# A change to a kernel

A Trainium2 kernel in raw Bass. Each change is traced through the code before it is run; then its result is given, and at the end why.

## The inputs

From the reference program:

~~~python
kernel_name = 'mk_seq_postln_d1_jaxref_r8_74b03e'
~~~

The reference program's inputs, by name, type and shape:

~~~text
L0_attn_x: float32 [8, 1024, 128]
L0_attn_Wq: float32 [128, 128]
L0_attn_bq: float32 [128]
L0_attn_Wk1: float32 [128, 128]
L0_attn_bk1: float32 [128]
L0_attn_Wk2: float32 [128, 128]
L0_attn_bk2: float32 [128]
L0_attn_Wv1: float32 [128, 128]
L0_attn_bv1: float32 [128]
L0_attn_Wv2: float32 [128, 128]
L0_attn_bv2: float32 [128]
L0_attn_g1: float32 [16]
L0_attn_g2: float32 [16]
L0_attn_g3: float32 [16]
L0_attn_g4: float32 [16]
L0_attn_ln_g: float32 [128]
L0_attn_ln_b: float32 [128]
L0_attn_Wo: float32 [128, 128]
L0_attn_bo: float32 [128]
L0_ffn_router_w: float32 [8, 128]
L0_ffn_router_b: float32 [8]
L0_ffn_w1: float32 [8, 128, 512]
L0_ffn_b1: float32 [8, 512]
L0_ffn_w2: float32 [8, 512, 128]
L0_ffn_b2: float32 [8, 128]
L0_ffn_gamma: float32 [128]
L0_ffn_beta: float32 [128]
~~~

## The kernel

This version passes the check below. Parts that the changes do not touch are left out, as marked.

~~~python
from contextlib import ExitStack
import concourse.bass as bass
from concourse import mybir
BATCHES, SEQ, C, HEADS, FF = 8, 1024, 128, 16, 512
HEAD = C // HEADS
EPS = 1e-5
TILE = 128
SEQ_TILES = SEQ // TILE
TILES = 4
GROUP = TILES * TILE
SEQ_GROUPS = SEQ // GROUP
GROUPS = BATCHES * SEQ_GROUPS
FCH = FF // 128
XW = C + 2
PERIOD = 4
def build(nc, x, Wq, bq, Wk1, bk1, Wk2, bk2, Wv1, bv1, Wv2, bv2, g1, g2, g3, g4, ln_g, ln_b, Wo, bo,
          w1, b1, w2, b2, gamma, beta, out):
    f32 = mybir.dt.float32
    f32r = mybir.dt.float32r
    ALU = mybir.AluOpType
    ACT = mybir.ActivationFunctionType
    x_v = x.rearrange("b (p t) c -> b p t c", t=SEQ_TILES)
    out_v = out.rearrange("b (p t) c -> b p t c", t=SEQ_TILES)
    ctx = ExitStack()
    with ctx:
        def sb(name, shape, dt=f32):
            return ctx.enter_context(nc.sbuf_tensor(name, shape, dt))
        def bank(name):
            return ctx.enter_context(nc.psum_tensor(name, [128, 512], f32))
        def sem(name):
            return ctx.enter_context(nc.semaphore(name))
        ident = sb("ident", [128, 128])
        ones = sb("ones", [128, 128])
        center = sb("center", [128, 128])
        inv_c = sb("inv_c", [128, 1])
        head_mask = sb("head_mask", [128, 128])
        w_raw = sb("w_raw", [128, 6, 128])
        AqT = sb("AqT", [128, XW])
        A_kv = sb("A_kv", [128, 5, 128])
        WoT = sb("WoT", [128, 128])
        Wog = sb("Wog", [128, 128])
        bv_rows = sb("bv_rows", [128, 3, 128])
# ... lines 43 to 46 left out
        lnb_wide = sb("lnb_wide", [128, 128])
        bo_rows = sb("bo_rows", [128, 128])
        u_rows = sb("u_rows", [128, 128])
# ... lines 50 to 59 left out
        X = [sb(f"X{i}", [128, SEQ_TILES, XW]) for i in range(2)]
# ... lines 61 to 68 left out
        M_half = sb("M_half", [128, 128])
        M_sb = sb("M_sb", [128, 128])
        PT_sb = sb("PT_sb", [128, XW])
        P_sb = sb("P_sb", [128, XW])
        xT = sb("xT", [128, GROUP])
        zT = sb("zT", [128, GROUP])
        zT_sq = sb("zT_sq", [128, GROUP])
        xu = [sb(f"xu{i}", [128, TILES, C]) for i in range(2)]
        std1 = sb("std1", [128, TILES])
        rstd1 = sb("rstd1", [128, TILES])
        y1 = sb("y1", [128, TILES, C])
        st2 = sb("st2", [128, TILES // 2, 6])
        std2 = sb("std2", [128, TILES])
        rstd2 = sb("rstd2", [128, TILES])
        x1 = sb("x1", [128, TILES, C])
# ... lines 84 to 94 left out
        y3 = sb("y3", [128, TILES, C])
        st4 = sb("st4", [128, TILES // 2, 6])
        std4 = sb("std4", [128, TILES])
        rstd4 = sb("rstd4", [128, TILES])
        res = [sb(f"res{i}", [128, TILES, C]) for i in range(2)]
        turn_ps = bank("turn_ps")
        z_ps = bank("z_ps")
        y_ps = bank("y_ps")
        up_ps = [bank("up_ps0"), bank("up_ps1"), bank("up_ps2")]
        down_ps = bank("down_ps")
        prep_ps = bank("prep_ps")
        var_ps = z_ps[:, 0:TILES]
        kv_ps = turn_ps[:, :].rearrange("p (j c) -> p j c", c=128)
        kv_loaded = sem("kv_loaded")
        bv_loaded = sem("bv_loaded")
# ... lines 110 to 122 left out
        A_ready = sem("A_ready")
        nbv_ready = sem("nbv_ready")
        u_done = sem("u_done")
        masks_ready = sem("masks_ready")
        u_ready = sem("u_ready")
        gram_done = sem("gram_done")
        ev_done = sem("ev_done")
        s_done = sem("s_done")
        pt_done = sem("pt_done")
        p_done = sem("p_done")
        xT_done = sem("xT_done")
        z_done = sem("z_done")
        var_done = sem("var_done")
        y_done = sem("y_done")
        x1T_done = sem("x1T_done")
        up_done = sem("up_done")
        down_done = sem("down_done")
        G_out = sem("G_out")
        PT_out = sem("PT_out")
        P_out = sem("P_out")
        xT_out = sem("xT_out")
        z_out = sem("z_out")
        std1_out = sem("std1_out")
        std2_out = sem("std2_out")
        std3_out = sem("std3_out")
        std4_out = sem("std4_out")
        x1hi_out = sem("x1hi_out")
        relu_out = sem("relu_out")
        EV_out = sem("EV_out")
        S_out = sem("S_out")
        w1_split = sem("w1_split")
        x1lo_out = sem("x1lo_out")
        r1_out = sem("r1_out")
        y1_out = sem("y1_out")
        st2_out = sem("st2_out")
        r2_out = sem("r2_out")
        x1_out = sem("x1_out")
        y2_out = sem("y2_out")
        st3_out = sem("st3_out")
        r3_out = sem("r3_out")
        y2n_out = sem("y2n_out")
        st4_out = sem("st4_out")
        r4_out = sem("r4_out")
        res_out = sem("res_out")
        xu_out = sem("xu_out")
        sq_out = sem("sq_out")
        m_step = sem("m_step")
        M_out = sem("M_out")
        x1b2_out = sem("x1b2_out")
        x1beta_out = sem("x1beta_out")
        y2g_out = sem("y2g_out")
        y3_out = sem("y3_out")
        def wait(eng, s, value):
            if isinstance(value, int) and value <= 0:
                return
            eng.wait_ge(s, value)
        def two(stats, k):
            return stats[:, :, k:6:3]
        def pairs(t, i):
            return t[:, 2 * i:2 * i + 2, :].rearrange("p t c -> p c t")
        def column(v):
            return v.rearrange("(p o) -> p o", o=1)
        def spread(v):
            return v.rearrange("(o c) -> o c", o=1).to_broadcast([128, C])
        def rows(t, n=TILES):
            return t.unsqueeze(1).to_broadcast([128, n, 128])
        def prepare(eng, b1_):
            wait(eng, S_out, b1_)
            wait(eng, pt_done, b1_ - 1)
            k = (b1_ - 1) * 4
            eng.tensor_tensor(gv[:, :, :], V_sb[:, :, :], gmask[:, 0:2, :], ALU.mult).then_inc(m_step, 1)
            eng.tensor_tensor(S12[:, :], S_sb[:, 0, :], S_sb[:, 1, :], ALU.mult).then_inc(m_step, 1)
            wait(eng, m_step, k + 2)
            eng.tensor_tensor(T_sb[:, :, :], S_sb[:, :, :], gv[:, :, :], ALU.mult).then_inc(m_step, 1)
            eng.tensor_tensor(S12g[:, :, :], rows(S12[:, :], 2), gmask[:, 2:4, :], ALU.mult).then_inc(m_step, 1)
            wait(eng, m_step, k + 4)
            eng.tensor_tensor(M_half[:, :], T_sb[:, 0, :], T_sb[:, 1, :], ALU.add).then_inc(M_out, 1)
            wait(eng, M_out, b1_ * 2 - 1)
            eng.tensor_tensor(M_sb[:, :], M_half[:, :], S12g[:, 0, :], ALU.add).then_inc(M_out, 1)
        class Step:
            def __init__(self, c, i=None):
                self.c, self.i = c, i
                self.s = c % PERIOD
                self.n = c if i is None else i * PERIOD + c
                def has(k):
                    return i is not None or 0 <= c + k < GROUPS
                self.cur, self.prev, self.prev2 = has(0), has(-1), has(-2)
                self.nxt, self.nxt2 = has(1), has(2)
                self.prep = c % 2 == 0 and has(2)
                self.gram = c % 2 == 1 and has(3)
            def seq(self, k):
                q = (self.c + k) // SEQ_GROUPS
                return q if self.i is None else self.i * (PERIOD // SEQ_GROUPS) + q
            def slot(self, k):
                return ((self.s + k) // SEQ_GROUPS) % 2
            def loads(self, k):
                q = (self.c + k) // PERIOD + 1
                return 16 * q if self.i is None else (self.i + q) * 16
        def run_steps(eng, body):
            first, loops = 2, (GROUPS - 5) // PERIOD
            for c in range(-2, first):
                body(Step(c))
            with eng.Fori(0, loops) as i:
                for c in range(first, first + PERIOD):
                    body(Step(c, i))
            for c in range(first + loops * PERIOD, GROUPS + 2):
                body(Step(c))
        ATTN_ROWS = 16 * (4 + 1)
        FFN_ROWS = 16 * 6
        block = ctx.enter_context(nc.Block())
        @block.sync
        def _(sp):
            def load_x(b, slot):
                sp.dma_start(X[slot][:, :, 0:C], x_v[b, :, :, :]).then_inc(x_loaded[slot], 16)
# ... lines 237 to 248 left out
            def store(b):
                for g in range(SEQ_GROUPS):
                    wait(sp, res_out, b * SEQ_GROUPS + (g + 1))
                    o = (out_v[b, :, :, :] if isinstance(b, int) else
                         out_v[bass.ds(b, 1), :, :, :].rearrange("o p t c -> (o p) t c"))
                    sp.dma_start(o[:, g * TILES:(g + 1) * TILES, :], res[g][:, :, :]).then_inc(res_free[g], 16)
            def reload(b, slot):
                wait(sp, xu_out, b * SEQ_GROUPS + SEQ_GROUPS)
                wait(sp, xT_done, b * SEQ_GROUPS + SEQ_GROUPS)
                sp.dma_start(X[slot][:, :, 0:C],
                             x_v[b + 2, :, :, :] if isinstance(b, int) else
                             x_v[bass.ds(b + 2, 1), :, :, :].rearrange("o p t c -> (o p) t c")
                             ).then_inc(x_loaded[slot], 16)
# ... lines 262 to 270 left out
            for g in range(SEQ_GROUPS):
                sp.wait_ge(res_free[g], 16 * (BATCHES + 1))
        @block.gpsimd
        def _(pool):
            pool.memset(ident[:, :], 0.0).then_inc(const_set, 1)
            pool.memset(head_mask[:, :], 1.0).then_inc(const_set, 1)
            pool.wait_ge(const_set, 1)
            pool.affine_select(out=ident[:, :], in_=ident[:, :], compare_op=ALU.not_equal, fill=1.0, base=0,
                               pattern=[[-1, 128]], channel_multiplier=1).then_inc(consts, 1)
            for i in range(2):
                pool.memset(X[i][:, :, C:C + 1], 1.0)
                pool.memset(X[i][:, :, C + 1:XW], 0.0)
            pool.memset(ones[:, :], 1.0)
            pool.memset(center[:, :], -1.0 / C)
            pool.memset(inv_c[:, :], 1.0 / C)
            pool.memset(eps_col[:, :], EPS)
            pool.memset(AqT[:, C + 1:XW], 0.0).then_inc(consts, 1)
            pool.wait_ge(const_set, 2)
            blocks = head_mask[:, :].rearrange("p (h j) -> p h j", j=HEAD)
# ... lines 290 to 294 left out
            for i, g in enumerate((g1, g3, g4, g2)):
                pool.dma_start(gcols[:, i:i + 1],
                               g.rearrange("(h o) -> h o", o=1).to_broadcast([HEADS, HEAD])).then_inc(attn_rows, 16)
            pool.dma_start(AqT[:, C:C + 1], column(bq)).then_inc(attn_rows, 16)
            for dst, v in ((b2_rows, b2[0, :]), (beta_rows, beta), (gamma_rows, gamma)):
# ... lines 300 to 305 left out
            def body(st):
                n, s = st.n, st.s
                if st.prep and st.c != -2:
                    prepare(pool, st.seq(2) + 1)
                if st.prev and st.c != GROUPS:
                    wait(pool, y2n_out, n)
                    pool.tensor_tensor(y2g[:, :, :], y2n[:, :, :], rows(gamma_rows[:, :]), ALU.mult).then_inc(y2g_out, 1)
                    wait(pool, y2g_out, n)
                    wait(pool, x1beta_out, n)
                    wait(pool, res_out, n - 1)
                    pool.tensor_tensor(y3[:, :, :], y2g[:, :, :], x1beta[(s - 1) % 2][:, :, :], ALU.add).then_inc(y3_out, 1)
                if st.nxt2:
                    m = n + 2
                    slot, g = st.slot(2), s % 2
                    wait(pool, x_loaded[slot], st.loads(2))
                    if st.c == -2:
                        pool.wait_ge(u_ready, 1)
                    wait(pool, y1_out, m - 1)
                    pool.tensor_tensor(xu[s % 2][:, :, :], X[slot][:, g * TILES:(g + 1) * TILES, 0:C],
                                       rows(u_rows[:, :]), ALU.add).then_inc(xu_out, 1)
                if st.nxt:
                    m = n + 1
                    wait(pool, x1_out, m + 1)
                    if st.c == -1:
                        pool.wait_ge(ffn_rows, FFN_ROWS)
                    wait(pool, y2_out, m - 1)
                    pool.tensor_tensor(x1b2[(s + 1) % 2][:, :, :], x1[:, :, :], rows(b2_rows[:, :]), ALU.add).then_inc(x1b2_out, 1)
                    wait(pool, y3_out, m - 1)
                    pool.tensor_tensor(x1beta[(s + 1) % 2][:, :, :], x1[:, :, :], rows(beta_rows[:, :]), ALU.add).then_inc(x1beta_out, 1)
            run_steps(pool, body)
        @block.scalar
        def _(act):
            for dst, v in ((cols[:, 2:3], column(ln_g)), (cols[:, 3:4], column(ln_b)), (bo_rows[:, :], spread(bo))):
                act.dma_start(dst, v).then_inc(ln_loaded, 16)
            act.wait_ge(consts, 2)
            act.activation(warm[:, :], eps_col[:, :], ACT.Sqrt)
            def output_weights():
                act.wait_ge(consts, 2)
                act.wait_ge(ln_loaded, 16 * 3)
                act.activation(lnb_wide[:, :], ones[:, :], ACT.Copy, scale=cols[:, 3:4]).then_inc(lnb_ready, 1)
                act.wait_ge(o_turned, 1)
                act.activation(WoT[:, :], down_ps[:, 0:128], ACT.Copy).then_inc(WoT_ready, 1)
                act.activation(Wog[:, :], down_ps[:, 0:128], ACT.Copy, scale=cols[:, 2:3]).then_inc(WoT_ready, 1)
            def std(src, dst, done, scale):
                act.activation(dst[:, :], src, ACT.Sqrt, bias=eps_col[:, :], scale=scale).then_inc(done, 1)
            def relu(st, k):
                n = st.n
                wait(act, up_done, n * FCH + (k + 1))
                act.activation(hT[:, k, :], up_ps[k % 3][:, :], ACT.Relu, bias=b1_sb[:, k:k + 1]).then_inc(relu_out, 1)
            def body(st):
                n, s = st.n, st.s
                if st.c == -2:
                    act.wait_ge(gram_done, 1)
                    act.activation(G_sb[:, :], prep_ps[:, 0:XW], ACT.Copy).then_inc(G_out, 1)
                    output_weights()
                if st.nxt:
                    m = n + 1
                    wait(act, z_done, m + 1)
                    wait(act, var_done, m)
                    act.activation(zT_sq[:, :], z_ps[:, :], ACT.Square, bias=P_sb[:, C:C + 1]).then_inc(sq_out, 1)
                    wait(act, y_done, m)
                    act.activation(zT[:, :], z_ps[:, :], ACT.Identity, bias=P_sb[:, C:C + 1]).then_inc(z_out, 1)
                if st.cur:
                    if st.c == 0:
                        act.wait_ge(ffn_rows, FFN_ROWS)
                    relu(st, 0)
                if st.prev:
                    wait(act, st3_out, n)
                    std(two(st3, 2), std3, std3_out, 1.0 / C)
                if st.cur:
                    relu(st, 1)
                    relu(st, 2)
                    relu(st, 3)
                if st.nxt:
                    wait(act, var_done, n + 2)
                    wait(act, r1_out, n + 1)
                    std(var_ps, std1, std1_out, 1.0)
                if st.nxt2:
                    m = n + 2
                    wait(act, xT_done, m + 1)
                    wait(act, z_done, m)
                    act.activation(xT[:, :], turn_ps[:, :], ACT.Copy).then_inc(xT_out, 1)
                if st.prep:
                    b = st.seq(2)
                    wait(act, pt_done, b + 1)
                    wait(act, p_done, b)
                    act.activation(PT_sb[:, :], prep_ps[:, 0:XW], ACT.Copy).then_inc(PT_out, 1)
                if st.nxt:
                    wait(act, st2_out, n + 2)
                    wait(act, r2_out, n + 1)
                    std(two(st2, 2), std2, std2_out, 1.0 / C)
                if st.prep:
                    b = st.seq(2)
                    wait(act, p_done, b + 1)
                    wait(act, z_done, b * 2)
                    act.activation(P_sb[:, 0:C + 1], prep_ps[:, 0:C + 1], ACT.Copy).then_inc(P_out, 1)
                if st.gram:
                    b = st.seq(3)
                    wait(act, gram_done, b + 1)
                    wait(act, ev_done, b)
                    wait(act, EV_out, b)
                    act.activation(G_sb[:, :], prep_ps[:, 0:XW], ACT.Copy).then_inc(G_out, 1)
                if st.nxt:
                    m = n + 1
                    wait(act, x1T_done, m + 1)
                    wait(act, up_done, m * FCH)
                    wait(act, x1lo_out, m)
                    act.activation(x1T_hi[:, :], turn_ps[:, :], ACT.Copy).then_inc(x1hi_out, 1)
                if st.prev:
                    wait(act, st4_out, n)
# ... lines 416 to 418 left out
        def _(dve):
            dve.wait_ge(consts, 1)
            dve.wait_ge(kv_turned, 1)
            dve.tensor_tensor(A_kv[:, 0:2, :], kv_ps[:, 0:2, :], rows(ident[:, :], 2), ALU.add)
            dve.tensor_tensor(A_kv[:, 2, :], kv_ps[:, 0, :], ident[:, :], ALU.add)
            dve.tensor_tensor(A_kv[:, 3:5, :], kv_ps[:, 2:4, :], rows(ident[:, :], 2), ALU.add).then_inc(A_ready, 1)
            dve.wait_ge(consts, 3)
            dve.tensor_tensor(center[:, :], center[:, :], ident[:, :], ALU.add)
            dve.wait_ge(bv_loaded, 16 * 3)
            dve.tensor_scalar(nbv_rows[:, :, :], bv_rows[:, 1:3, :], float(SEQ), None, ALU.mult).then_inc(nbv_ready, 1)
            def factors():
                dve.wait_ge(attn_rows, ATTN_ROWS)
                for i in range(4):
                    dve.tensor_scalar(gmask[:, i, :], head_mask[:, :], gcols[:, i:i + 1], 1.0 / (SEQ * SEQ), ALU.mult, ALU.mult)
                dve.wait_ge(qo_loaded, 16 * 2)
                dve.tensor_tensor(AqT[:, 0:C], w_raw[:, 5, :], ident[:, :], ALU.add).then_inc(masks_ready, 1)
            def u_row():
                dve.wait_ge(u_done, 1)
                dve.wait_ge(ln_loaded, 16 * 3)
                dve.tensor_tensor(u_rows[:, :], y_ps[:, 0:C], bo_rows[:, :], ALU.add).then_inc(u_ready, 1)
            def stats(t, st, done):
                for i in range(TILES // 2):
                    last = dve.bn_stats(st[:, i, :], pairs(t, i))
                last.then_inc(done, 1)
            def normalize(dst, src, st, rstd, done):
                for t in range(TILES):
                    last = dve.tensor_scalar(dst[:, t, :], src[:, t, :], st[:, t // 2, 3 * (t % 2) + 1:3 * (t % 2) + 2],
                                             rstd[:, t:t + 1], ALU.subtract, ALU.mult)
                last.then_inc(done, 1)
            def body(st):
                n, s = st.n, st.s
                if st.prep:
                    b = st.seq(2)
                    if st.c == -2:
                        dve.wait_ge(nbv_ready, 1)
                    wait(dve, ev_done, b + 1)
                    wait(dve, s_done, b)
# ... lines 456 to 460 left out
                    dve.tensor_tensor(V_sb[:, :, :].rearrange("p j c -> p (j c)"), prep_ps[:, 256:512],
                                      nbv_rows[:, :, :].rearrange("p j c -> p (j c)"), ALU.add).then_inc(EV_out, 1)
                if st.prev:
                    wait(dve, down_done, n)
                    wait(dve, x1b2_out, n)
                    dve.tensor_tensor(y2[:, :, :], down_ps[:, :].rearrange("p (t c) -> p t c", c=C),
                                      x1b2[(s - 1) % 2][:, :, :], ALU.add).then_inc(y2_out, 1)
                    wait(dve, y2_out, n)
                    stats(y2, st3, st3_out)
                if st.prep:
# ... lines 471 to 475 left out
                    for j in range(2):
                        last = dve.scalar_tensor_tensor(out=S_sb[:, j, :], in0=V_sb[:, 1 - j, :],
                                                        scalar=cols[:, j:j + 1],
                                                        in1=prep_ps[:, j * 128:(j + 1) * 128],
                                                        op0=ALU.mult, op1=ALU.add)
                    last.then_inc(S_out, 1)
                if st.c == -2:
                    factors()
                    u_row()
                if st.c == -1:
                    dve.wait_ge(ffn_rows, FFN_ROWS)
                    dve.tensor_copy(w1_hi[:, :], w1_sb[:, :]).then_inc(w1_split, 1)
                    dve.wait_ge(w1_split, 1)
                    dve.tensor_tensor(w1_lo[:, :], w1_sb[:, :], w1_hi[:, :].bitcast(f32), ALU.subtract).then_inc(w1_split, 1)
                if st.prev:
                    wait(dve, std3_out, n)
                    dve.reciprocal(rstd3[:, :], std3[:, :]).then_inc(r3_out, 1)
                    wait(dve, r3_out, n)
                    normalize(y2n, y2, st3, rstd3, y2n_out)
                if st.prev2:
                    wait(dve, std4_out, n - 1)
                    dve.reciprocal(rstd4[:, :], std4[:, :]).then_inc(r4_out, 1)
                    wait(dve, r4_out, n - 1)
                    wait(dve, res_free[s % 2], st.seq(-2) * 16 + 16)
                    normalize(res[s % 2], y3, st4, rstd4, res_out)
                if st.c == -2:
                    dve.wait_ge(masks_ready, 1)
                    prepare(dve, 1)
                if st.nxt:
                    m = n + 1
                    wait(dve, std1_out, m + 1)
                    dve.reciprocal(rstd1[:, :], std1[:, :]).then_inc(r1_out, 1)
                    wait(dve, r1_out, m + 1)
                    wait(dve, y_done, m + 1)
                    wait(dve, xu_out, m + 1)
                    for t in range(TILES):
                        last = dve.scalar_tensor_tensor(out=y1[:, t, :], in0=y_ps[:, t * C:(t + 1) * C],
                                                        scalar=rstd1[:, t:t + 1], in1=xu[(s + 1) % 2][:, t, :],
                                                        op0=ALU.mult, op1=ALU.add)
                    last.then_inc(y1_out, 1)
                    wait(dve, y1_out, m + 1)
                    stats(y1, st2, st2_out)
                if st.nxt:
                    m = n + 1
                    wait(dve, std2_out, m + 1)
                    dve.reciprocal(rstd2[:, :], std2[:, :]).then_inc(r2_out, 1)
                    wait(dve, r2_out, m + 1)
                    wait(dve, x1T_done, m)
                    wait(dve, x1beta_out, m)
                    normalize(x1, y1, st2, rstd2, x1_out)
                if st.c == GROUPS:
                    wait(dve, y2n_out, n)
                    dve.tensor_tensor(y2g[:, :, :], y2n[:, :, :], rows(gamma_rows[:, :]), ALU.mult).then_inc(y2g_out, 1)
                    wait(dve, y2g_out, n)
                    dve.tensor_tensor(y3[:, :, :], y2g[:, :, :], x1beta[(s - 1) % 2][:, :, :], ALU.add).then_inc(y3_out, 1)
                if st.prev:
                    wait(dve, y3_out, n)
                    stats(y3, st4, st4_out)
                if st.nxt:
                    m = n + 1
                    wait(dve, x1hi_out, m + 1)
                    wait(dve, up_done, m * FCH)
                    dve.tensor_tensor(x1T_lo[:, :], turn_ps[:, :], x1T_hi[:, :].bitcast(f32), ALU.subtract).then_inc(x1lo_out, 1)
            run_steps(dve, body)
        @block.tensor
        def _(pe):
            def mm(o, lhsT, rhs, start=True, stop=True, **kw):
                return pe.matmul(o, lhsT, rhs, start=start, stop=stop, **kw)
            def turn_kv():
                pe.wait_ge(consts, 1)
                pe.wait_ge(kv_loaded, 16 * 4)
                for i in range(4):
                    last = pe.transpose(kv_ps[:, i, :], w_raw[:, i, :], ident[:, :])
                last.then_inc(kv_turned, 1)
            def turn_o():
                pe.wait_ge(qo_loaded, 16 * 2)
                pe.transpose(down_ps[:, 0:128], w_raw[:, 4, :], ident[:, :]).then_inc(o_turned, 1)
                pe.wait_ge(lnb_ready, 1)
                pe.wait_ge(WoT_ready, 2)
                mm(y_ps[:, 0:C], lnb_wide[:, :], WoT[:, :]).then_inc(u_done, 1)
            def gram(b1_, m, slot):
                wait(pe, x_loaded[slot], m)
                wait(pe, P_out, b1_ - 1)
                for t in range(SEQ_TILES):
                    last = mm(prep_ps[:, 0:XW], X[slot][:, t, 0:C], X[slot][:, t, :],
                              start=(t == 0), stop=(t == SEQ_TILES - 1))
                last.then_inc(gram_done, 1)
            def up(n, k):
                if isinstance(n, int) and n == 0:
                    pe.wait_ge(w1_split, 2)
                wait(pe, x1hi_out, n + 1)
                if k >= 3:
                    wait(pe, relu_out, n * FCH + (k - 2))
                part = slice(k * 128, (k + 1) * 128)
                mm(up_ps[k % 3][:, :], w1_hi[:, part], x1T_hi[:, :], start=True, stop=False)
                mm(up_ps[k % 3][:, :], w1_lo[:, part], x1T_hi[:, :], start=False, stop=False)
                wait(pe, x1lo_out, n + 1)
                mm(up_ps[k % 3][:, :], w1_hi[:, part], x1T_lo[:, :], start=False, stop=True).then_inc(up_done, 1)
            def attention_matrix(b):
                wait(pe, M_out, (b + 1) * 2)
                mm(prep_ps[:, 0:XW], M_sb[:, :], AqT[:, :], start=True, stop=False)
                mm(prep_ps[:, C:C + 1], S12g[:, 1, :], ones[:, 0:1], start=False, stop=True).then_inc(pt_done, 1)
            def body(st):
                n, s = st.n, st.s
                if st.c == -2:
                    turn_kv()
# ... lines 582 to 591 left out
                    turn_o()
                if st.nxt:
                    m = n + 1
                    wait(pe, xT_out, m + 1)
                    wait(pe, P_out, st.seq(1) + 1)
                    wait(pe, std1_out, m)
                    mm(z_ps[:, :], P_sb[:, 0:C], xT[:, :]).then_inc(z_done, 1)
                if st.cur:
                    up(n, 0)
                    up(n, 1)
                if st.prep:
                    b = st.seq(2)
                    wait(pe, EV_out, b + 1)
                    for j in range(2):
                        last = mm(prep_ps[:, j * 128:(j + 1) * 128], A_kv[:, 3 + j, :], E_sb[:, j, :])
                    last.then_inc(s_done, 1)
                if st.cur:
                    up(n, 2)
                    up(n, 3)
                if st.nxt:
                    m = n + 1
                    wait(pe, z_out, m + 1)
                    wait(pe, sq_out, m + 1)
                    for t in range(TILES):
                        last = mm(z_ps[:, t:t + 1], zT_sq[:, t * TILE:(t + 1) * TILE], inv_c[:, :])
                    last.then_inc(var_done, 1)
                    wait(pe, y1_out, m)
                    for t in range(TILES):
                        last = mm(y_ps[:, t * C:(t + 1) * C], zT[:, t * TILE:(t + 1) * TILE], Wog[:, :])
                    last.then_inc(y_done, 1)
                if st.c == -2:
                    pe.wait_ge(masks_ready, 1)
                if st.c == -1:
                    pe.wait_ge(u_ready, 1)
                if st.nxt2:
                    m = n + 2
                    slot, g = st.slot(2), s % 2
                    wait(pe, x_loaded[slot], st.loads(2))
                    wait(pe, x1lo_out, n + 1)
                    for t in range(TILES):
                        last = pe.transpose(turn_ps[:, t * TILE:(t + 1) * TILE], X[slot][:, g * TILES + t, 0:C], ident[:, :])
                    last.then_inc(xT_done, 1)
                if st.cur:
                    wait(pe, relu_out, n * FCH + FCH)
                    wait(pe, y2_out, n)
                    for t in range(TILES):
                        if t == 2 and st.prep:
                            attention_matrix(st.seq(2))
                        for k in range(FCH):
                            last = mm(down_ps[:, t * C:(t + 1) * C], hT[:, k, t * TILE:(t + 1) * TILE], w2_sb[:, k, :],
                                      start=(k == 0), stop=(k == FCH - 1))
                    last.then_inc(down_done, 1)
                elif st.prep:
                    attention_matrix(st.seq(2))
                if st.prep:
                    b = st.seq(2)
                    wait(pe, PT_out, b + 1)
                    mm(prep_ps[:, 0:C], PT_sb[:, 0:C], center[:, :])
                    mm(prep_ps[:, C:C + 1], center[:, :], PT_sb[:, C:C + 1]).then_inc(p_done, 1)
                if st.gram:
                    gram(st.seq(3) + 1, st.loads(3), st.slot(3))
                if st.nxt:
                    m = n + 1
                    wait(pe, x1_out, m + 1)
                    wait(pe, xT_out, min(n + 3, GROUPS) if isinstance(n, int) else n + 3)
                    for t in range(TILES):
                        last = pe.transpose(turn_ps[:, t * TILE:(t + 1) * TILE], x1[:, t, :], ident[:, :])
                    last.then_inc(x1T_done, 1)
            run_steps(pe, body)
_ATTN = ['x', 'Wq', 'bq', 'Wk1', 'bk1', 'Wk2', 'bk2', 'Wv1', 'bv1', 'Wv2', 'bv2', 'g1', 'g2', 'g3', 'g4',
         'ln_g', 'ln_b', 'Wo', 'bo']
_FFN = ['w1', 'b1', 'w2', 'b2', 'gamma', 'beta']
_INS = ['L0_attn_' + n for n in _ATTN] + ['L0_ffn_' + n for n in _FFN]
def kernel(**inputs):
# ... lines 666 to 671 left out
    for name in _INS:
        a = _np.ascontiguousarray(inputs[name])
        arrays[f"in_{name}"] = a
        args.append(nc.dram_tensor(f"in_{name}", a.shape, _mybir.dt.from_np(a.dtype), kind="ExternalInput").ap())
    out = nc.dram_tensor("out_0", (BATCHES, SEQ, C), _mybir.dt.float32, kind="ExternalOutput").ap()
# ... lines 677 to 680 left out
~~~

## The check

Each version is built for the chip and then run in the instruction-level simulator with its race detector on. The run must end, and the outputs must be finite and agree with the reference within bounds. A version can fail by a data race, a semaphore race, a deadlock, NaN or inf, wrong values, a read of memory that it has not written, or a refusal by the build. The simulator fills memory that was never written with NaN and refuses most reads of bytes that still belong to an earlier tile. The race detector takes semaphore waits and drains, with what follows from them, as order. Queue order serves between TensorE's matmuls and transposes, except in the row-tile case below; on another engine it does not order a compute instruction's write after an earlier compute instruction's read, whatever the distance. It also counts as data races, when nothing orders them, two engines on one PSUM bank and 32-partition quadrant, reads included; two matmuls from different row tiles of one tiling mode into one bank and quadrant; and two Pool instructions in which different Q7 cores both read or both write the same 16 partitions, the cores being counted from each operand's start partition. A wait on an engine's compute instruction covers its earlier compute instructions. Most reads of SBUF or PSUM bytes last written under another tensor's name are refused, padding included.

## Change 1, to the kernel above

~~~diff
--- before.py
+++ after.py
@@ -31,8 +31,8 @@
             return ctx.enter_context(nc.semaphore(name))
         ident = sb("ident", [128, 128])
         ones = sb("ones", [128, 128])
-        center = sb("center", [128, 128])
-        inv_c = sb("inv_c", [128, 1])
+        center = sb("center", [128, 2, 128])
+        spread64 = sb("spread64", [128, 128], f32r)
         head_mask = sb("head_mask", [128, 128])
         w_raw = sb("w_raw", [128, 6, 128])
         AqT = sb("AqT", [128, XW])
@@ -69,10 +69,12 @@
         M_half = sb("M_half", [128, 128])
         M_sb = sb("M_sb", [128, 128])
         PT_sb = sb("PT_sb", [128, XW])
-        P_sb = sb("P_sb", [128, XW])
-        xT = sb("xT", [128, GROUP])
-        zT = sb("zT", [128, GROUP])
-        zT_sq = sb("zT_sq", [128, GROUP])
+        PQ_hi = sb("PQ_hi", [128, 512], f32r)
+        PQ_lo = sb("PQ_lo", [128, 256], f32r)
+        xT_hi = sb("xT_hi", [128, GROUP], f32r)
+        xT_lo = sb("xT_lo", [128, GROUP], f32r)
+        z_sq = sb("z_sq", [128, TILES, C])
+        z_sum = sb("z_sum", [128, TILES])
         xu = [sb(f"xu{i}", [128, TILES, C]) for i in range(2)]
         std1 = sb("std1", [128, TILES])
         rstd1 = sb("rstd1", [128, TILES])
@@ -98,12 +100,10 @@
         rstd4 = sb("rstd4", [128, TILES])
         res = [sb(f"res{i}", [128, TILES, C]) for i in range(2)]
         turn_ps = bank("turn_ps")
-        z_ps = bank("z_ps")
-        y_ps = bank("y_ps")
+        z_ps = [bank("z_ps0"), bank("z_ps1")]
         up_ps = [bank("up_ps0"), bank("up_ps1"), bank("up_ps2")]
         down_ps = bank("down_ps")
         prep_ps = bank("prep_ps")
-        var_ps = z_ps[:, 0:TILES]
         kv_ps = turn_ps[:, :].rearrange("p (j c) -> p j c", c=128)
         kv_loaded = sem("kv_loaded")
         bv_loaded = sem("bv_loaded")
@@ -123,6 +123,8 @@
         A_ready = sem("A_ready")
         nbv_ready = sem("nbv_ready")
         u_done = sem("u_done")
+        zw_done = sem("zw_done")
+        zw_ready = sem("zw_ready")
         masks_ready = sem("masks_ready")
         u_ready = sem("u_ready")
         gram_done = sem("gram_done")
@@ -132,16 +134,14 @@
         p_done = sem("p_done")
         xT_done = sem("xT_done")
         z_done = sem("z_done")
-        var_done = sem("var_done")
-        y_done = sem("y_done")
         x1T_done = sem("x1T_done")
         up_done = sem("up_done")
         down_done = sem("down_done")
         G_out = sem("G_out")
         PT_out = sem("PT_out")
-        P_out = sem("P_out")
-        xT_out = sem("xT_out")
-        z_out = sem("z_out")
+        PQhi_out = sem("PQhi_out")
+        xThi_out = sem("xThi_out")
+        sq_out = sem("sq_out")
         std1_out = sem("std1_out")
         std2_out = sem("std2_out")
         std3_out = sem("std3_out")
@@ -152,6 +152,8 @@
         S_out = sem("S_out")
         w1_split = sem("w1_split")
         x1lo_out = sem("x1lo_out")
+        xTlo_out = sem("xTlo_out")
+        PQlo_out = sem("PQlo_out")
         r1_out = sem("r1_out")
         y1_out = sem("y1_out")
         st2_out = sem("st2_out")
@@ -165,7 +167,6 @@
         r4_out = sem("r4_out")
         res_out = sem("res_out")
         xu_out = sem("xu_out")
-        sq_out = sem("sq_out")
         m_step = sem("m_step")
         M_out = sem("M_out")
         x1b2_out = sem("x1b2_out")
@@ -281,8 +282,7 @@
                 pool.memset(X[i][:, :, C:C + 1], 1.0)
                 pool.memset(X[i][:, :, C + 1:XW], 0.0)
             pool.memset(ones[:, :], 1.0)
-            pool.memset(center[:, :], -1.0 / C)
-            pool.memset(inv_c[:, :], 1.0 / C)
+            pool.memset(center[:, 0, :], -1.0 / C)
             pool.memset(eps_col[:, :], EPS)
             pool.memset(AqT[:, C + 1:XW], 0.0).then_inc(consts, 1)
             pool.wait_ge(const_set, 2)
@@ -339,6 +339,7 @@
                 act.dma_start(dst, v).then_inc(ln_loaded, 16)
             act.wait_ge(consts, 2)
             act.activation(warm[:, :], eps_col[:, :], ACT.Sqrt)
+            act.activation(spread64[:, :], ones[:, :], ACT.Copy, scale=1.0 / 64)
             def output_weights():
                 act.wait_ge(consts, 2)
                 act.wait_ge(ln_loaded, 16 * 3)
@@ -346,6 +347,8 @@
                 act.wait_ge(o_turned, 1)
                 act.activation(WoT[:, :], down_ps[:, 0:128], ACT.Copy).then_inc(WoT_ready, 1)
                 act.activation(Wog[:, :], down_ps[:, 0:128], ACT.Copy, scale=cols[:, 2:3]).then_inc(WoT_ready, 1)
+                act.wait_ge(zw_done, 1)
+                act.activation(center[:, 1, :], up_ps[1][:, 0:C], ACT.Copy).then_inc(zw_ready, 1)
             def std(src, dst, done, scale):
                 act.activation(dst[:, :], src, ACT.Sqrt, bias=eps_col[:, :], scale=scale).then_inc(done, 1)
             def relu(st, k):
@@ -360,11 +363,13 @@
                     output_weights()
                 if st.nxt:
                     m = n + 1
-                    wait(act, z_done, m + 1)
-                    wait(act, var_done, m)
-                    act.activation(zT_sq[:, :], z_ps[:, :], ACT.Square, bias=P_sb[:, C:C + 1]).then_inc(sq_out, 1)
-                    wait(act, y_done, m)
-                    act.activation(zT[:, :], z_ps[:, :], ACT.Identity, bias=P_sb[:, C:C + 1]).then_inc(z_out, 1)
+                    wait(act, r1_out, m)
+                    for t in range(TILES):
+                        wait(act, z_done, m * TILES + (t + 1))
+                        act.activation(z_sq[:, t, :], z_ps[t // 2][:, t % 2 * 256:t % 2 * 256 + C], ACT.Square,
+                                       accum_out=z_sum[:, t:t + 1]).then_inc(sq_out, 1)
+                    wait(act, sq_out, m * TILES + TILES)
+                    std(z_sum[:, :], std1, std1_out, 1.0 / C)
                 if st.cur:
                     if st.c == 0:
                         act.wait_ge(ffn_rows, FFN_ROWS)
@@ -376,15 +381,12 @@
                     relu(st, 1)
                     relu(st, 2)
                     relu(st, 3)
-                if st.nxt:
-                    wait(act, var_done, n + 2)
-                    wait(act, r1_out, n + 1)
-                    std(var_ps, std1, std1_out, 1.0)
                 if st.nxt2:
                     m = n + 2
                     wait(act, xT_done, m + 1)
-                    wait(act, z_done, m)
-                    act.activation(xT[:, :], turn_ps[:, :], ACT.Copy).then_inc(xT_out, 1)
+                    wait(act, z_done, m * TILES)
+                    wait(act, xTlo_out, m)
+                    act.activation(xT_hi[:, :], turn_ps[:, :], ACT.Copy).then_inc(xThi_out, 1)
                 if st.prep:
                     b = st.seq(2)
                     wait(act, pt_done, b + 1)
@@ -397,8 +399,8 @@
                 if st.prep:
                     b = st.seq(2)
                     wait(act, p_done, b + 1)
-                    wait(act, z_done, b * 2)
-                    act.activation(P_sb[:, 0:C + 1], prep_ps[:, 0:C + 1], ACT.Copy).then_inc(P_out, 1)
+                    wait(act, z_done, b * (SEQ_GROUPS * TILES))
+                    act.activation(PQ_hi[:, :], prep_ps[:, :], ACT.Copy).then_inc(PQhi_out, 1)
                 if st.gram:
                     b = st.seq(3)
                     wait(act, gram_done, b + 1)
@@ -423,7 +425,7 @@
             dve.tensor_tensor(A_kv[:, 2, :], kv_ps[:, 0, :], ident[:, :], ALU.add)
             dve.tensor_tensor(A_kv[:, 3:5, :], kv_ps[:, 2:4, :], rows(ident[:, :], 2), ALU.add).then_inc(A_ready, 1)
             dve.wait_ge(consts, 3)
-            dve.tensor_tensor(center[:, :], center[:, :], ident[:, :], ALU.add)
+            dve.tensor_tensor(center[:, 0, :], center[:, 0, :], ident[:, :], ALU.add)
             dve.wait_ge(bv_loaded, 16 * 3)
             dve.tensor_scalar(nbv_rows[:, :, :], bv_rows[:, 1:3, :], float(SEQ), None, ALU.mult).then_inc(nbv_ready, 1)
             def factors():
@@ -435,7 +437,7 @@
             def u_row():
                 dve.wait_ge(u_done, 1)
                 dve.wait_ge(ln_loaded, 16 * 3)
-                dve.tensor_tensor(u_rows[:, :], y_ps[:, 0:C], bo_rows[:, :], ALU.add).then_inc(u_ready, 1)
+                dve.tensor_tensor(u_rows[:, :], up_ps[0][:, 0:C], bo_rows[:, :], ALU.add).then_inc(u_ready, 1)
             def stats(t, st, done):
                 for i in range(TILES // 2):
                     last = dve.bn_stats(st[:, i, :], pairs(t, i))
@@ -487,42 +489,45 @@
                     dve.tensor_copy(w1_hi[:, :], w1_sb[:, :]).then_inc(w1_split, 1)
                     dve.wait_ge(w1_split, 1)
                     dve.tensor_tensor(w1_lo[:, :], w1_sb[:, :], w1_hi[:, :].bitcast(f32), ALU.subtract).then_inc(w1_split, 1)
+                if st.c == -2:
+                    dve.wait_ge(masks_ready, 1)
+                    prepare(dve, 1)
+                if st.nxt:
+                    m = n + 1
+                    wait(dve, std1_out, m + 1)
+                    dve.reciprocal(rstd1[:, :], std1[:, :]).then_inc(r1_out, 1)
+                    wait(dve, r1_out, m + 1)
+                    wait(dve, xu_out, m + 1)
+                    for t in range(TILES):
+                        last = dve.scalar_tensor_tensor(out=y1[:, t, :], in0=z_ps[t // 2][:, t % 2 * 256 + C:t % 2 * 256 + 256],
+                                                        scalar=rstd1[:, t:t + 1], in1=xu[(s + 1) % 2][:, t, :],
+                                                        op0=ALU.mult, op1=ALU.add)
+                    last.then_inc(y1_out, 1)
+                    wait(dve, y1_out, m + 1)
+                    stats(y1, st2, st2_out)
                 if st.prev:
                     wait(dve, std3_out, n)
                     dve.reciprocal(rstd3[:, :], std3[:, :]).then_inc(r3_out, 1)
                     wait(dve, r3_out, n)
                     normalize(y2n, y2, st3, rstd3, y2n_out)
+                if st.nxt:
+                    m = n + 1
+                    wait(dve, std2_out, m + 1)
+                    dve.reciprocal(rstd2[:, :], std2[:, :]).then_inc(r2_out, 1)
+                    wait(dve, r2_out, m + 1)
+                    wait(dve, x1T_done, m)
+                    wait(dve, x1beta_out, m)
+                    normalize(x1, y1, st2, rstd2, x1_out)
                 if st.prev2:
                     wait(dve, std4_out, n - 1)
                     dve.reciprocal(rstd4[:, :], std4[:, :]).then_inc(r4_out, 1)
                     wait(dve, r4_out, n - 1)
                     wait(dve, res_free[s % 2], st.seq(-2) * 16 + 16)
                     normalize(res[s % 2], y3, st4, rstd4, res_out)
-                if st.c == -2:
-                    dve.wait_ge(masks_ready, 1)
-                    prepare(dve, 1)
-                if st.nxt:
-                    m = n + 1
-                    wait(dve, std1_out, m + 1)
-                    dve.reciprocal(rstd1[:, :], std1[:, :]).then_inc(r1_out, 1)
-                    wait(dve, r1_out, m + 1)
-                    wait(dve, y_done, m + 1)
-                    wait(dve, xu_out, m + 1)
-                    for t in range(TILES):
-                        last = dve.scalar_tensor_tensor(out=y1[:, t, :], in0=y_ps[:, t * C:(t + 1) * C],
-                                                        scalar=rstd1[:, t:t + 1], in1=xu[(s + 1) % 2][:, t, :],
-                                                        op0=ALU.mult, op1=ALU.add)
-                    last.then_inc(y1_out, 1)
-                    wait(dve, y1_out, m + 1)
-                    stats(y1, st2, st2_out)
-                if st.nxt:
-                    m = n + 1
-                    wait(dve, std2_out, m + 1)
-                    dve.reciprocal(rstd2[:, :], std2[:, :]).then_inc(r2_out, 1)
-                    wait(dve, r2_out, m + 1)
-                    wait(dve, x1T_done, m)
-                    wait(dve, x1beta_out, m)
-                    normalize(x1, y1, st2, rstd2, x1_out)
+                if st.nxt2:
+                    m = n + 2
+                    wait(dve, xThi_out, m + 1)
+                    dve.tensor_tensor(xT_lo[:, :], turn_ps[:, :], xT_hi[:, :].bitcast(f32), ALU.subtract).then_inc(xTlo_out, 1)
                 if st.c == GROUPS:
                     wait(dve, y2n_out, n)
                     dve.tensor_tensor(y2g[:, :, :], y2n[:, :, :], rows(gamma_rows[:, :]), ALU.mult).then_inc(y2g_out, 1)
@@ -531,6 +536,12 @@
                 if st.prev:
                     wait(dve, y3_out, n)
                     stats(y3, st4, st4_out)
+                if st.prep:
+                    b = st.seq(2)
+                    wait(dve, PQhi_out, b + 1)
+                    dve.tensor_tensor(PQ_lo[:, :], prep_ps[:, 0:256], PQ_hi[:, 0:256].bitcast(f32), ALU.subtract)
+                    dve.tensor_tensor(PQ_hi[64:128, 256:512], prep_ps[64:128, 256:512],
+                                      PQ_hi[64:128, 256:512].bitcast(f32), ALU.subtract).then_inc(PQlo_out, 1)
                 if st.nxt:
                     m = n + 1
                     wait(dve, x1hi_out, m + 1)
@@ -552,10 +563,12 @@
                 pe.transpose(down_ps[:, 0:128], w_raw[:, 4, :], ident[:, :]).then_inc(o_turned, 1)
                 pe.wait_ge(lnb_ready, 1)
                 pe.wait_ge(WoT_ready, 2)
-                mm(y_ps[:, 0:C], lnb_wide[:, :], WoT[:, :]).then_inc(u_done, 1)
+                mm(up_ps[0][:, 0:C], lnb_wide[:, :], WoT[:, :]).then_inc(u_done, 1)
+                pe.wait_ge(nbv_ready, 1)
+                mm(up_ps[1][:, 0:C], center[:, 0, :], Wog[:, :]).then_inc(zw_done, 1)
             def gram(b1_, m, slot):
                 wait(pe, x_loaded[slot], m)
-                wait(pe, P_out, b1_ - 1)
+                wait(pe, PQlo_out, b1_ - 1)
                 for t in range(SEQ_TILES):
                     last = mm(prep_ps[:, 0:XW], X[slot][:, t, 0:C], X[slot][:, t, :],
                               start=(t == 0), stop=(t == SEQ_TILES - 1))
@@ -575,6 +588,13 @@
                 wait(pe, M_out, (b + 1) * 2)
                 mm(prep_ps[:, 0:XW], M_sb[:, :], AqT[:, :], start=True, stop=False)
                 mm(prep_ps[:, C:C + 1], S12g[:, 1, :], ones[:, 0:1], start=False, stop=True).then_inc(pt_done, 1)
+            def centered(b):
+                if isinstance(b, int) and b == 0:
+                    pe.wait_ge(zw_ready, 1)
+                wait(pe, PT_out, b + 1)
+                both = center[:, :, :].rearrange("p j c -> p (j c)")
+                mm(prep_ps[:, 0:256], PT_sb[:, 0:C], both)
+                mm(prep_ps[:, 256:512], PT_sb[:, C:C + 1].to_broadcast([128, 128]), both).then_inc(p_done, 1)
             def body(st):
                 n, s = st.n, st.s
                 if st.c == -2:
@@ -592,10 +612,16 @@
                     turn_o()
                 if st.nxt:
                     m = n + 1
-                    wait(pe, xT_out, m + 1)
-                    wait(pe, P_out, st.seq(1) + 1)
-                    wait(pe, std1_out, m)
-                    mm(z_ps[:, :], P_sb[:, 0:C], xT[:, :]).then_inc(z_done, 1)
+                    wait(pe, PQlo_out, st.seq(1) + 1)
+                    wait(pe, y1_out, m)
+                    wait(pe, xTlo_out, m + 1)
+                    for t in range(TILES):
+                        o = z_ps[t // 2][:, t % 2 * 256:t % 2 * 256 + 256]
+                        part = slice(t * TILE, (t + 1) * TILE)
+                        mm(o, spread64[:, :], PQ_hi[:, 256:512], start=True, stop=False)
+                        mm(o, xT_hi[:, part], PQ_hi[:, 0:256], start=False, stop=False)
+                        mm(o, xT_hi[:, part], PQ_lo[:, :], start=False, stop=False)
+                        mm(o, xT_lo[:, part], PQ_hi[:, 0:256], start=False, stop=True).then_inc(z_done, 1)
                 if st.cur:
                     up(n, 0)
                     up(n, 1)
@@ -608,17 +634,6 @@
                 if st.cur:
                     up(n, 2)
                     up(n, 3)
-                if st.nxt:
-                    m = n + 1
-                    wait(pe, z_out, m + 1)
-                    wait(pe, sq_out, m + 1)
-                    for t in range(TILES):
-                        last = mm(z_ps[:, t:t + 1], zT_sq[:, t * TILE:(t + 1) * TILE], inv_c[:, :])
-                    last.then_inc(var_done, 1)
-                    wait(pe, y1_out, m)
-                    for t in range(TILES):
-                        last = mm(y_ps[:, t * C:(t + 1) * C], zT[:, t * TILE:(t + 1) * TILE], Wog[:, :])
-                    last.then_inc(y_done, 1)
                 if st.c == -2:
                     pe.wait_ge(masks_ready, 1)
                 if st.c == -1:
@@ -632,28 +647,27 @@
                         last = pe.transpose(turn_ps[:, t * TILE:(t + 1) * TILE], X[slot][:, g * TILES + t, 0:C], ident[:, :])
                     last.then_inc(xT_done, 1)
                 if st.cur:
-                    wait(pe, relu_out, n * FCH + FCH)
                     wait(pe, y2_out, n)
                     for t in range(TILES):
                         if t == 2 and st.prep:
                             attention_matrix(st.seq(2))
+                        if t == 3 and st.prep:
+                            centered(st.seq(2))
                         for k in range(FCH):
+                            if t == 0:
+                                wait(pe, relu_out, n * FCH + (k + 1))
                             last = mm(down_ps[:, t * C:(t + 1) * C], hT[:, k, t * TILE:(t + 1) * TILE], w2_sb[:, k, :],
                                       start=(k == 0), stop=(k == FCH - 1))
                     last.then_inc(down_done, 1)
                 elif st.prep:
                     attention_matrix(st.seq(2))
-                if st.prep:
-                    b = st.seq(2)
-                    wait(pe, PT_out, b + 1)
-                    mm(prep_ps[:, 0:C], PT_sb[:, 0:C], center[:, :])
-                    mm(prep_ps[:, C:C + 1], center[:, :], PT_sb[:, C:C + 1]).then_inc(p_done, 1)
+                    centered(st.seq(2))
                 if st.gram:
                     gram(st.seq(3) + 1, st.loads(3), st.slot(3))
                 if st.nxt:
                     m = n + 1
                     wait(pe, x1_out, m + 1)
-                    wait(pe, xT_out, min(n + 3, GROUPS) if isinstance(n, int) else n + 3)
+                    wait(pe, xTlo_out, n + 3 if st.nxt2 else GROUPS)
                     for t in range(TILES):
                         last = pe.transpose(turn_ps[:, t * TILE:(t + 1) * TILE], x1[:, t, :], ident[:, :])
                     last.then_inc(x1T_done, 1)
~~~

### Trace

1. Hunks in order.
- `center` becomes `[128, 2, 128]`; `inv_c` goes; `spread64` (f32r) is new.
- `P_sb`, `xT`, `zT`, `zT_sq` give way to `PQ_hi`, `PQ_lo`, `xT_hi`, `xT_lo`, `z_sq`, `z_sum`.
- PSUM: `z_ps`, `y_ps` and `var_ps` become `z_ps[0]` and `z_ps[1]`.
- Semaphores: `var_done`, `y_done`, `P_out`, `xT_out`, `z_out` go; `zw_done`, `zw_ready`, `PQhi_out`, `PQlo_out`, `xThi_out`, `xTlo_out` come. `z_done` and `sq_out` now count 4 per group.
- Pool: the memset covers only `center[:, 0, :]`.
- ACT: writes `spread64` and `center[:, 1, :]`, does four Square activations with `accum_out`, an early `std1`, and the copies to `xT_hi` and `PQ_hi`.
- DVE: `u_rows` reads `up_ps[0]`; y1 reads `z_ps`; the blocks are reordered; `xT_lo`, `PQ_lo` and the lower half of `PQ_hi` are new.
- PE: two setup products in `up_ps`, `centered`, four matmuls per z tile, no variance or y matmuls, and the relu wait moves inside the down loop.

2. PSUM space. The banks are turn, z0, z1, up0, up1, up2, down and prep: eight of 2 KiB, exactly the 16 KiB per partition. Each z tile is 256 fp32 wide. Tiles 0 and 1 are columns 0:256 and 256:512 of `z_ps[0]`; tiles 2 and 3 are the same in `z_ps[1]`. No output crosses a bank.

3. Setup values. `spread64` comes from `ones`; ACT has waited `consts` 2, which the `AqT` memset increments after the `ones` memset, so `ones` is set. `center[:, 0, :]` gets its identity on DVE before `nbv_ready`, and PE waits `nbv_ready` before `mm(up_ps[1]...)`. `Wog` is covered by `WoT_ready` 2. ACT then writes `center[:, 1, :]` after `zw_done`, and `centered(0)` waits `zw_ready`. All bytes are written before they are read. `up_ps[0]` is next written at c=0, after PE waits `u_ready` at c=-1; `up_ps[1]` also, after `zw_ready`.

4. Algebra. `center[:, 0, :]` is I - 1/C, symmetric, so the second half is its product with Wog. `centered` gives P·[center | center·Wog] in columns 0:256 and the bias row, replicated on 128 partitions, in 256:512. ACT rounds it all into `PQ_hi`. DVE replaces partitions 64:128 of the bias half with the remainder. Then 1/64 · (64·hi + 64·lo) restores hi+lo. The three x products are hi·hi, hi·lo and lo·hi. The mean square of centred z is `z_sum` scaled by 1/C, as `std` does. The values hold.

5. Does the in-place DVE update of `PQ_hi` race with ACT or PE? DVE waits `PQhi_out` b+1; PE waits `PQlo_out` of `seq(1)+1` before z. ACT overwrites it only after `z_done` reaches b*8, meaning all earlier groups. For b=1, that is 8, groups 0 and 1. `PQ_lo` follows through `PQhi_out`. This closes. Its operands are one PSUM and one SBUF input, within the Vector rule of at most one PSUM tensor, with both SBUF sides starting at partition 64.

6. Can the reordered queues deadlock? c=-2: PE transposes x for m=0, ACT writes `xT_hi`, PE runs `attention_matrix(0)` after `prepare(dve, 1)`, ACT copies `PT_sb`, PE runs `centered(0)`, ACT writes `PQ_hi`, and DVE, having done `xT_lo`, does `PQ_lo`. c=-1: z for m=0 needs `PQlo_out` 1 and `xTlo_out` 1, both produced. In a middle step such as c=2, PE issues z, ACT squares, then relu 0; DVE has done y2 and st3 after `down_done` 2, then y1, so std3 can run and relu 1..3 follow. PE then transposes x and reaches the down loop; at t=3 `centered` waits `PT_out`, which ACT reaches after `xT_hi`. No cycle. At the last nxt step, c=14, `nxt2` is false and the x1T wait is `GROUPS`=16, matched by `xTlo_out` at c=13.

7. Are the `z_ps` banks kept apart between PE and ACT within one group? m=0, c=-1. PE issues for t=0 four matmuls into `z_ps[0]` 0:256, the last with `.then_inc(z_done, 1)`. It goes straight on to t=1 with `o = z_ps[t // 2][...]`, again `z_ps[0]`, columns 256:512. There is no wait inside the loop. ACT runs `wait(act, z_done, m * TILES + (t + 1))`, which is `z_done >= 1` at t=0, and reads `z_ps[0]` columns 0:128 over all 128 partitions.

8. Does anything order that read against t=1's matmuls? Value 1 proves only that t=0's last matmul is done; t=1 increments to 2, which ACT awaits only before its second Square. PE waits on nothing from ACT until later. So the t=0 read and the t=1 writes are unordered, on the same bank and in all four quadrants. Disjoint columns do not help: the Trainium skill's PSUM page states that two engines on one bank and quadrant collide whether the bytes are the same or disjoint, and says to guard by bank × quadrant.

9. The same happens at t=2: ACT waits for 3 and reads `z_ps[1]` while t=3's four matmuls write it. t=1 and t=3 are clean, since no further z matmul of that group enters their bank. It repeats in all 16 groups.

10. Across groups: PE waits `y1_out` m before z of group m. y1 on DVE follows `std1_out`, which follows the four Squares through `sq_out`, so both readers of the banks are finished. DVE's read of `z_ps` follows ACT's through `std1_out`. `z_sum` is rewritten after `r1_out` m, which follows the earlier `std1_out`. These close.

11. Remaining places. `turn_ps`: DVE reads it after `xThi_out`, and PE waits `xTlo_out` before the x1 transposes. `prep_ps`: ACT reads after `p_done`, DVE after `PQhi_out`, and gram waits `PQlo_out`. In the down loop t=0 waits relu k+1 for each k, and later t need nothing more. The omitted DVE lines at EV and S are not decided here.

12. The forecast is an unordered PE write and ACT read on bank `z_ps[0]`, met in the first z group at c=-1. It is present by wait structure on every schedule, since no semaphore orders the pair. No build refusal or earlier deadlock was found in the printed lines.

Verdict before the run: it fails with a data race (chance of passing: 5 in 100).

### Result

The version failed with a data race.

~~~text
PsumBankConflict: PSUM bank conflict (core 0): Activation READ(z_ps0) and the earlier PE WRITE(z_ps0) both use PSUM bank 1, partitions 0-31, and nothing orders them: the earlier instruction is PE instruction #35 and engine Activation is only synchronized with PE instructions through #31.
Prior Instruction I-1833 :  PE Matmult out=[dt.float32@z_ps0_set+256:[[512, 128], [1, 256]]] in=[dt.float32r@PQ_hi_set:[[512, 128], [1, 256]], dt.float32r@xT_lo_set+128:[[512, 128], [1, 128]]] start_tensor_calc=False stop_tensor_calc=True tile_size=(128, 128) tile_position=(0, 0)  update:S[z_done]++1
Current Instruction I-488 : ACT Activation wait:S[z_done]>=1 out=[dt.float32@z_sq_set:[[512, 128], [1, 128]], dt.float32@z_sum_set:[[4, 128], [1, 1]]] in=[dt.float32@z_ps0_set:[[512, 128], [1, 128]], 0, 1, 0] func=ActivationFunctionType.Square  update:S[sq_out]++1
~~~

## Trying a fix

Steps 7 to 9 found this: Activation's Square waits z_done>=1, covering PE through #31, while PE #35 ends tile 1 in z_ps0, PSUM bank 1. Each Square has to wait for both tiles of its bank: z_done 2 for z_ps0, 4 for z_ps1.

~~~diff
--- before.py
+++ after.py
@@ -366,5 +366,5 @@
                     wait(act, r1_out, m)
                     for t in range(TILES):
-                        wait(act, z_done, m * TILES + (t + 1))
+                        wait(act, z_done, m * TILES + (t // 2 * 2 + 2))
                         act.activation(z_sq[:, t, :], z_ps[t // 2][:, t % 2 * 256:t % 2 * 256 + C], ACT.Square,
                                        accum_out=z_sum[:, t:t + 1]).then_inc(sq_out, 1)
~~~

The waits become 2, 2, 4, 4 per group, so no matmul of the group enters a bank still being read; the next group stays behind y1_out. PE issues all four tiles without waiting on the Squares, so no deadlock arises, and no space is added. The remaining risk is a fault hidden behind this one, such as rounding in the f32r split or an order resting on left-out lines. Chance of passing: 83 in 100.

The patched version passed the check.

The pass confirms that Activation now reads each z bank only after both of its tiles are written, in every group; the patched version was not run on a chip. The patch cures the fault and keeps the change's other lines. It gives up the overlap of an even tile's Square with the next tile's matmuls, which the bank rule forbids. A PE wait on `sq_out` before each odd tile would also order them.

## Why change 1 failed

The deciding rule is in the Trainium skill's PSUM page and in the stated check: the bank and quadrant count, not the columns. The earlier kernel made z with one matmul and one increment, and its later writes to `z_ps` waited for `sq_out` and `z_out`.

A chip would be exposed too: the page reports `PSUM_COLLISION` and mostly wrong read data when accesses overlap in time. That is likely here, but no chip run is shown.

The trace in hindsight. Steps 7 and 8 decided it and hold, and the message confirms them. Step 9's second pair, tiles 2 and 3 in `z_ps[1]`, is not named by the message; the same patch removes it. The simulator pass of the patched version, which keeps the other changes, settles step 6's deadlock question and the left-out EV and S lines of step 11 for the check only.

To carry over. When a change packs several separately signalled matmul outputs into one PSUM bank, check that each read by another engine is ordered, before or after, against every write into the same bank and quadrant, and not just against the write of its own columns.
